# A change to a kernel

A Trainium2 kernel in raw Bass. Each change is traced through the code before it is run; then its result is given, and at the end why.

## The inputs

From the reference program:

~~~python
kernel_name = 'mk_adj_preln_d4_adj_512_a4b08d'
~~~

The reference program's inputs, by name, type and shape:

~~~text
x: float32 [2708, 512]
adj: float32 [2708, 2708]
L0_gnn_W: float32 [512, 512]
L0_gnn_a: float32 [1024, 1]
L0_gnn_wtrans: float32 [1024, 512]
L1_gnn_W: float32 [512, 512]
L1_gnn_a1: float32 [64, 8]
L1_gnn_a2: float32 [64, 8]
L1_gnn_a_ln: float32 [64]
L1_gnn_b_ln: float32 [64]
L2_gnn_W: float32 [512, 512]
L3_gnn_weight: float32 [512, 512]
L3_gnn_bias: float32 [512]
L3_gnn_node_w: float32 [512, 1]
L3_gnn_edge_w: float32 [512, 512]
~~~

## The kernel

This version passes the check below. Parts that the changes do not touch are left out, as marked.

~~~python
from contextlib import ExitStack
import concourse.bass as bass
from concourse import mybir
F32 = mybir.dt.float32
F16 = mybir.dt.float16
BF16 = mybir.dt.bfloat16
ALU = mybir.AluOpType
ACT = mybir.ActivationFunctionType
AXX = mybir.AxisListType.X
RMAX = bass.bass_isa.ReduceOp.max
RADD = bass.bass_isa.ReduceOp.add
P = 128
N = 2708
T = -(-N // P)
NP = T * P
LAST = N - (T - 1) * P
D = 512
KC = D // P
H = 8
DH = D // H
IB = T // 2
BW = 2 * P
BIG = 1e30
# ... lines 24 to 27 left out
CHUNKS = [(0, 2), (2, 4), (6, 6), (12, 6), (18, 4)]
def free(t):
    return t + 1
def done(t):
    return t + 3
def ds(start, size):
    return bass.ds(start, size)
def wait_count(eng, sem, count, gate):
    eng.wait_ge(sem, count)
    eng.sem_inc(gate, 1)
# ... lines 38 to 40 left out
    def sb(self, name, shape, dt=F32):
        return self.stack.enter_context(self.nc.sbuf_tensor(f"{self.prefix}_{name}", [P] + list(shape), dt))
    def ps(self, name, shape, dt=F32):
        return self.stack.enter_context(self.nc.psum_tensor(f"{self.prefix}_{name}", [P] + list(shape), dt))
    def sems(self, names):
        made = [self.nc.alloc_semaphore(f"{self.prefix}_{n}") for n in names.split()]
        self.semaphores += made
        return made
# ... lines 49 to 77 left out
    def step(t):
        for lead, stage in stages:
            if 0 <= t + lead < T:
                stage(t + lead, (t + lead) % 2)
# ... lines 82 to 86 left out
    for first, stop in zip(cuts, cuts[1:]):
# ... lines 88 to 98 left out
    dve.tensor_scalar(w_hi[:], w[:], WS, None, ALU.mult).then_inc(s["w_hi"], 1)
    dve.wait_ge(s["w_hi"], 1)
    dve.scalar_tensor_tensor(w_lo[:], w[:], WS, w_hi[:], ALU.mult, ALU.subtract).then_inc(s["w_lo"], 1)
# ... lines 102 to 105 left out
        last = pe.matmul(out, a_lo[:, k, :], b_hi[:, k, columns], start=False, stop=(k == KC - 1), skip_group_check=True)
    return last
def loop_tiles(eng, step):
    with eng.Fori(0, T - 1, 2) as t:
        for b in range(2):
            step(t + b, b)
class Chain:
    def __init__(self, dve, link, asked, answered):
        self.dve, self.link, self.asked, self.answered = dve, link, asked, answered
        self.steps = self.questions = 0
# ... lines 116 to 123 left out
    def scale(self, out, a, s1, op0=ALU.mult, s2=None, op1=ALU.bypass):
# ... lines 125 to 166 left out
    for n, (out, function, of, scale) in enumerate(questions):
        act.wait_ge(asked, n + 1)
        act.activation(out, of, function, scale=scale).then_inc(answered, 1)
def setup(nc, dram, keep):
    with ExitStack() as stack:
        kit = Kit(nc, stack, "setup")
# ... lines 173 to 175 left out
            def _(sp):
                sp.dma_start(keep["ident"][:], dram["ident"]).then_inc(loaded, 16)
                sp.wait_ge(loaded, 16)
            @block.vector
            def _(dve):
                dve.wait_ge(loaded, 16)
                dve.tensor_copy(keep["ident16"][:], keep["ident"][:]).then_inc(made, 1)
            @block.gpsimd
            def _(pool):
                pool.memset(keep["ones16"][:], 1.0).then_inc(made, 1)
                pool.wait_ge(made, 2)
        kit.close()
def prep0(nc, dram, keep):
    with ExitStack() as stack:
        kit = Kit(nc, stack, "p0")
        x_all, h = kit.sb("x_all", [T, D]), kit.sb("h", [2, D])
        hT_hi, hT_lo = kit.sb("hT_hi", [2, KC, P], F16), kit.sb("hT_lo", [2, KC, P], F16)
        NX = 2 * D + 2
        w = kit.sb("w", [KC, NX])
        w_hi, w_lo = kit.sb("w_hi", [KC, NX], F16), kit.sb("w_lo", [KC, NX], F16)
# ... lines 196 to 204 left out
        x_in = kit.sems(" ".join(f"x_in{c}" for c in range(len(CHUNKS))))
# ... lines 206 to 239 left out
                def finish(t, b):
                    act.wait_ge(prod_done, done(t))
                    act.activation(flat(z_hi[:, ds(t, 1), :]), main[:, b, :], ACT.Copy, scale=1 / WS).then_inc(z_hi_done, 1)
# ... lines 243 to 252 left out
                def transpose(t, b):
                    pe.wait_ge(h_ready, t + 1)
                    pe.wait_ge(lo_done, free(t))
                    for k in range(KC):
                        last = pe.transpose(tp[:, b, k, :], h[:, b, k * P:(k + 1) * P], keep["ident"][:])
                    last.then_inc(tp_ready, 1)
# ... lines 259 to 282 left out
                def add(t, b):
                    wait_count(pool, z_lo_done, done(t), gate)
                    for n, part in enumerate((z_hi, z_lo)):
                        if n == 1 or not isinstance(t, int) or t > 0:
                            wait_count(pool, zsum_made, 2 * t + n, gate)
                        pool.tensor_tensor(zsum[:], zsum[:], flat(part[:, ds(t, 1), :]), ALU.add).then_inc(zsum_made, 1)
# ... lines 289 to 307 left out
                def low(t, b):
                    dve.wait_ge(z_hi_done, t + 1)
                    dve.scalar_tensor_tensor(flat(z_lo[:, ds(t, 1), :]), main[:, b, :], 1 / WS, flat(z_hi[:, ds(t, 1), :]),
                                             ALU.mult, ALU.subtract).then_inc(z_lo_done, 1)
# ... lines 312 to 320 left out
def attention0(nc, dram, keep):
    with ExitStack() as stack:
        kit = Kit(nc, stack, "m0")
        HJ, UNITS, HN = T // 2, IB * T, NP // 2
        RR, RS, RE, RM, RP = 2, 3, 2, 3, 5
        at32 = kit.sb("at32", [2, HJ, BW])
        at16 = kit.sb("at16", [2, HJ, BW], F16)
        u_row, v_row, g_row = kit.sb("u_row", [2, BW]), kit.sb("v_row", [NP]), kit.sb("g_row", [2, 2, BW])
        a_rows, am, dropped = kit.sb("a_rows", [2, HN]), kit.sb("am", [2, HN], BF16), kit.sb("dropped", [HN], BF16)
        vx, top, sign, one = kit.sb("vx", [2, 2, 2]), kit.sb("top", [2, 2]), kit.sb("sign", [2, 2]), kit.sb("one", [1])
        s1, s2, g = kit.sb("s1", [2, 2]), kit.sb("s2", [2, 2]), kit.sb("g", [2, 2])
        negv, cd = kit.sb("negv", [T]), kit.sb("cd", [D])
        r, sc, e, pm = kit.sb("r", [RR, BW]), kit.sb("sc", [RS, 2, BW]), kit.sb("e", [RE, 2, BW]), kit.sb("pm", [RM, 2, BW])
# ... lines 334 to 336 left out
        acc = kit.ps("acc", [3, 2, D])
# ... lines 338 to 341 left out
        at_in, at16_ready, at16_out = (kit.sems(f"{n}0 {n}1") for n in ("at_in", "at16_ready", "at16_out"))
# ... lines 343 to 361 left out
                def load_mask(ib, half):
                    if ib > 0:
                        sp.wait_ge(pm_made, (ib - 1) * T + (half + 1) * HJ)
                        sp.wait_ge(at16_ready[half], ib)
                    sp.dma_start(at32[:, half], dram["adjT"][ib, :, js(half), :]).then_inc(at_in[half], 16)
# ... lines 367 to 377 left out
                def load_x(ib):
                    if ib > 0:
                        sp.wait_ge(x_out, 16 * ib)
                    sp.dma_start(x[:], x_blocks("x0")[ib]).then_inc(x_in, 16)
# ... lines 382 to 411 left out
            def _(pool):
                pool.memset(sign[:, 0, :], 1.0)
                pool.memset(sign[:, 1, :], -1.0)
                pool.memset(one[:], 1.0).then_inc(set_up, 1)
# ... lines 416 to 523 left out
                def low(m):
                    dve.wait_ge(hi_made, m + 1)
                    if m >= RP:
                        dve.wait_ge(p_used, m - RP + 1)
                    dve.tensor_tensor(p_lo[:, m % RP], pm[:, m % RM], p_hi[:, m % RP], ALU.subtract).then_inc(lo_made, 1)
# ... lines 529 to 552 left out
                def finish(ib):
                    dve.wait_ge(plus_made, ib + 1)
                    dve.wait_ge(elu_made, ib + 1)
                    dve.scalar_tensor_tensor(x[:], o[:], 1.0, x[:], ALU.min, ALU.add).then_inc(x_made, 1)
# ... lines 557 to 642 left out
                def sums(ib, j, q, s, lo):
                    part = (p_hi, p_lo)[lo][:, (ib * T + j) % RP, s, q * P:(q + 1) * P]
                    return pe.matmul(rowsum[:, ib % 2, 2 * q + s:2 * q + s + 1], part, ones[:, 0:1],
                                     start=(j == 0 and q == 0 and s == 0 and lo == 0), stop=(j == T - 1 and lo == 1), skip_group_check=True)
# ... lines 647 to 683 left out
def prep1(nc, dram, keep):
    with ExitStack() as stack:
        kit = Kit(nc, stack, "p1")
        x_all, h = kit.sb("x_all", [T, D]), kit.sb("h", [2, D])
        hT_hi, hT_lo = kit.sb("hT_hi", [2, KC, P], F16), kit.sb("hT_lo", [2, KC, P], F16)
        NX = D + 2 * H
        w = kit.sb("w", [KC, NX])
        w_hi, w_lo = kit.sb("w_hi", [KC, NX], F16), kit.sb("w_lo", [KC, NX], F16)
# ... lines 692 to 697 left out
        ss, at = kit.sb("ss", [H, T]), kit.sb("at", [2 * H, T])
# ... lines 699 to 705 left out
        x_in = kit.sems(" ".join(f"x_in{c}" for c in range(len(CHUNKS))))
# ... lines 707 to 732 left out
                def store(t, b):
                    sp.wait_ge(c_made, done(t))
                    sp.dma_start(dram["c1"].rearrange("(t p) d -> t p d", p=P)[ds(t, 1)].rearrange("o p d -> p (o d)"),
                                 c_out[:, b, :]).then_inc(c_stored[b], 16)
# ... lines 737 to 871 left out
STEEP = 2.0 ** 80
# ... lines 873 to 877 left out
        kit = Kit(nc, stack, "m1")
# ... lines 879 to 883 left out
        at = kit.sb("at", [IB, T, BW], F16)
# ... lines 885 to 896 left out
        acc = kit.ps("acc", [2, 4, 512])
        r, f1, f2, d1, d2, nv = (keep[n] for n in ("r1", "f1", "f2", "d1", "d2", "nv"))
        iso = keep["iso"]
        at_in, u_in, c_in, y_out = (kit.sems(n) for n in
                                    (" ".join(f"at_in{i}" for i in range(NB)), "u_in0 u_in1 u_in2", "c_in0 c_in1", "y_out0 y_out1"))
# ... lines 902 to 1172 left out
def prep2(nc, dram, keep):
    with ExitStack() as stack:
        kit = Kit(nc, stack, "p2")
# ... lines 1176 to 1178 left out
        w_hi, w_lo = kit.sb("w_hi", [KC, D], F16), kit.sb("w_lo", [KC, D], F16)
# ... lines 1180 to 1187 left out
        DUOS = T // 2
        GROUPS = [(0, 4), (4, 8), (12, 10)]
        y_in, x_in = (kit.sems(" ".join(f"{n}{d}" for d in range(DUOS))) for n in ("y_in", "x_in"))
# ... lines 1191 to 1199 left out
        hn, mn, t1, t2, ln, tt, ee, th, ga, co = (v[:, i, :] for i in range(10))
# ... lines 1201 to 1203 left out
        with nc.Block() as block:
# ... lines 1205 to 1219 left out
            def _(pool):
                pool.memset(one[:], 1.0).then_inc(one_made, 1)
            @block.scalar
            def _(act):
# ... lines 1224 to 1243 left out
                def finish(t):
# ... lines 1245 to 1248 left out
                    act.activation(sq[:, t % 2, 1, :], main[:, t % 2, :], ACT.Square, scale=1 / WS,
                                   accum_out=ssq[:, 1, t:t + 1]).then_inc(msq_made, 1)
# ... lines 1251 to 1286 left out
            def _(pe):
# ... lines 1288 to 1294 left out
                def products(t):
                    pe.wait_ge(lo_done, t + 1)
                    if t >= 2:
                        pe.wait_ge(msq_made, t - 1)
                    split_product(pe, main[:, t % 2, :], hT_hi[:, t % 2], hT_lo[:, t % 2], w_hi, w_lo, slice(0, D)).then_inc(prod_done, 1)
# ... lines 1300 to 1348 left out
                dve.tensor_scalar(w_hi[:], w[:], WS, None, ALU.mult).then_inc(s["w_hi"], 1)
                shift(0)
                dve.wait_ge(s["w_hi"], 1)
                dve.scalar_tensor_tensor(w_lo[:], w[:], WS, w_hi[:], ALU.mult, ALU.subtract).then_inc(s["w_lo"], 1)
# ... lines 1353 to 1413 left out
def midpoint2(nc, dram, keep):
    with ExitStack() as stack:
        kit = Kit(nc, stack, "m2")
        HJ = T // 2
        at = keep["at_first"]
# ... lines 1419 to 1421 left out
        hi = kit.ps("hi", [2, D])
        lo = kit.ps("lo", [2, D])
        small = kit.ps("small", [2, 512])
        xs_hi, xs_lo, gcol, factor = keep["xs_hi"], keep["xs_lo"], keep["gcol"], keep["factor"]
        at_in, r_out = kit.sems("at_in0 at_in1"), kit.sems("r_out0 r_out1")
# ... lines 1427 to 1435 left out
        with nc.Block() as block:
            @block.sync
            def _(sp):
# ... lines 1439 to 1446 left out
                def store(ib):
                    for q in range(2):
                        wait_count(sp, rel_made, 2 * ib + q + 1, gate)
                        sp.dma_start(dram["part2"].rearrange("(t p) d -> t p d", p=P)[ds(2 * ib + q, 1)].rearrange(
                            "o p d -> p (o d)"), rel[:, q, :]).then_inc(r_out[q], 16)
# ... lines 1452 to 1543 left out
def prep3(nc, dram, keep):
    with ExitStack() as stack:
        kit = Kit(nc, stack, "p3")
        x_all, h = kit.sb("x_all", [T, D]), kit.sb("h", [2, D])
        hT_hi, hT_lo = kit.sb("hT_hi", [2, KC, P], F16), kit.sb("hT_lo", [2, KC, P], F16)
        NX = 2 * D + 1
        w = kit.sb("w", [KC, NX])
        w_hi, w_lo = kit.sb("w_hi", [KC, NX], F16), kit.sb("w_lo", [KC, NX], F16)
# ... lines 1552 to 1560 left out
        s_hi, s_lo, e_hi, e_lo, node = (keep[n] for n in ("s_hi", "s_lo", "e_hi", "e_lo", "node"))
        x_in = kit.sems(" ".join(f"x_in{c}" for c in range(len(CHUNKS))))
# ... lines 1563 to 1570 left out
        with nc.Block() as block:
# ... lines 1572 to 1585 left out
                    sp.dma_start(tiles(dram["x3"])[:, t0:t0 + n, :], x_all[:, t0:t0 + n, :]).then_inc(x_out, 16)
                sp.wait_ge(x_out, 16 * len(CHUNKS))
            @block.gpsimd
            def _(pool):
                pool.wait_ge(m_made, 1)
                pool.partition_all_reduce(gmall, gm, P, RMAX).then_inc(m_all, 1)
                pool.wait_ge(answered, 1)
                pool.partition_all_reduce(gzall, gz, P, RADD).then_inc(z_all, 1)
            @block.scalar
            def _(act):
                def normalise(t, b):
                    act.wait_ge(s["nmr"], t + 1)
                    act.wait_ge(tp_ready, free(t))
                    act.activation(h[:, b, :], flat(x_all[:, ds(t, 1), :]), ACT.Relu,
                                   bias=nmr[:, b:b + 1], scale=rstd[:, b:b + 1]).then_inc(h_ready, 1)
# ... lines 1601 to 1604 left out
                def finish(t, b):
                    act.wait_ge(prod_done, done(t))
                    act.activation(flat(s_hi[:, ds(t, 1), :]), main[:, b, :], ACT.Copy, scale=1 / WS).then_inc(s_hi_made, 1)
                    act.activation(e_hi[:, :, ds(t * P, P)], edge[:, b], ACT.Copy, scale=1 / WS).then_inc(e_hi_made, 1)
                act.sem_inc(tp_ready, 2)
                pipeline(act, (2, high), (4, lambda t, b: root(act, t, b, std, s)), (3, normalise), (0, finish))
                act.wait_ge(asked, 1)
                act.activation(ne[:], nl[:], ACT.Exp, accum_out=gz).then_inc(answered, 1)
            @block.tensor
            def _(pe):
                def transpose(t, b):
                    pe.wait_ge(h_ready, t + 1)
                    pe.wait_ge(lo_done, free(t))
# ... lines 1618 to 1620 left out
                def products(t, b):
                    pe.wait_ge(lo_done, done(t))
                    pe.wait_ge(s_lo_done, free(t))
                    split_product(pe, main[:, b, :], hT_hi[:, b], hT_lo[:, b], w_hi, w_lo, slice(0, D))
                    pe.wait_ge(e_lo_done, free(t))
                    for m in range(KC):
                        of = slice(D + m * P, D + (m + 1) * P)
# ... lines 1628 to 1631 left out
                    pe.wait_ge(nl_done, done(t - 1))
                    split_product(pe, small[:, b, 0:1], hT_hi[:, b], hT_lo[:, b], w_hi, w_lo, slice(2 * D, NX)).then_inc(prod_done, 1)
                pipeline(pe, (2, transpose), (1, products),
                         before=[(-1, lambda: pe.wait_ge(s["w_lo"], 1))])
            @block.vector
            def _(dve):
# ... lines 1638 to 1640 left out
                def residual(c):
                    t0, n = CHUNKS[c]
                    dve.wait_ge(x_in[c], 16)
# ... lines 1644 to 1649 left out
                def split(t, b):
                    dve.wait_ge(hi_ready, t + 1)
                    dve.tensor_tensor(hT_lo[:, b], tp[:, b], hT_hi[:, b], ALU.subtract).then_inc(lo_done, 1)
                def dots(t, b):
                    dve.wait_ge(prod_done, done(t))
                    dve.tensor_scalar(nl[:, ds(t, 1)], small[:, b, 0:1], 1 / WS, None, ALU.mult).then_inc(nl_done, 1)
                def low(t, b):
                    dve.wait_ge(s_hi_made, t + 1)
                    dve.scalar_tensor_tensor(flat(s_lo[:, ds(t, 1), :]), main[:, b, :], 1 / WS, flat(s_hi[:, ds(t, 1), :]),
                                             ALU.mult, ALU.subtract).then_inc(s_lo_done, 1)
                    dve.wait_ge(e_hi_made, t + 1)
                    dve.scalar_tensor_tensor(e_lo[:, :, ds(t * P, P)], edge[:, b], 1 / WS, e_hi[:, :, ds(t * P, P)],
                                             ALU.mult, ALU.subtract).then_inc(e_lo_done, 1)
                here = residual
                pipeline(dve, (0, dots), (2, split), (5, lambda t, b: moments(dve, t, b, x_all, stats, mv, std, s, gate)),
                         (4, lambda t, b: shift(dve, t, b, mv, std, rstd, nmr, h_ready, s, gate)), (0, low),
                         before=[(-4, weights)] + [(t0 - 6, lambda c=c: here(c)) for c, (t0, n) in enumerate(CHUNKS)])
                dve.wait_ge(nl_done, done(T - 1))
                dve.wait_ge(v_in, 16)
                ch = Chain(dve, link, asked, answered)
                ch.scale(valid[:], valid[:], BIG, ALU.mult, -BIG, ALU.add)
                ch.pair(nl[:], nl[:], valid[:], ALU.add)
                dve.tensor_reduce(gm, nl[:], AXX, ALU.max).then_inc(m_made, 1)
                dve.wait_ge(m_all, 1)
                ch.scale(nl[:], nl[:], gmall, ALU.subtract)
                ch.ask()
                dve.wait_ge(z_all, 1)
                ch.invert(gzall, gzall)
                ch.scale(nl[:], keep["iso"][:], -1.0, ALU.mult, 1.0, ALU.add)
                ch.fused(node[:], ne[:], gzall, nl[:], ALU.mult, ALU.mult)
        kit.close()
# ... lines 1681 to 1881 stand in the diff
        kit = Kit(nc, stack, "keep")
        keep = {"ident": kit.sb("ident", [P]), "ident16": kit.sb("ident16", [P], F16),
                "ones16": kit.sb("ones16", [P], F16), "iso": kit.sb("iso", [T]), "factor": kit.sb("factor", [T])}
        setup(nc, dram, keep)
        with ExitStack() as layer:
            kit = Kit(nc, layer, "keep0")
            keep |= {"z_hi": kit.sb("z_hi", [T, 2 * D], F16), "z_lo": kit.sb("z_lo", [T, 2 * D], F16),
                     "uv": kit.sb("uv", [2, T]), "cs0": kit.sb("cs0", [2 * D]),
                     "v08": kit.sb("v08", [T]), "v02": kit.sb("v02", [T])}
            prep0(nc, dram, keep)
            attention0(nc, dram, keep)
        with ExitStack() as layer:
            kit = Kit(nc, layer, "keep1")
# ... lines 1895 to 1897 left out
        with ExitStack() as layer:
            kit = Kit(nc, layer, "keep2")
            keep |= {"xs_hi": kit.sb("xs_hi", [T, D], F16), "xs_lo": kit.sb("xs_lo", [T, D], F16), "gcol": kit.sb("gcol", [T, 3], F16),
                     "at_first": kit.sb("at_first", [2, T // 2, BW], F16)}
            prep2(nc, dram, keep)
            midpoint2(nc, dram, keep)
        with ExitStack() as layer:
            kit = Kit(nc, layer, "keep3")
            keep |= {n: kit.sb(n, [T, D], F16) for n in ("s_hi", "s_lo")}
            keep |= {n: kit.sb(n, [KC, NP], F16) for n in ("e_hi", "e_lo")}
            keep["node"] = kit.sb("node", [T])
            prep3(nc, dram, keep)
            attention3(nc, dram, keep)
def layouts(inputs):
    import numpy as np
    x, adj = np.asarray(inputs["x"]), np.asarray(inputs["adj"])
# ... lines 1914 to 1916 left out
    rows = np.zeros((NP, NP), f32)
# ... lines 1918 to 1941 left out
    dram = {name: nc.dram_tensor(name, a.shape, F32, kind="ExternalInput").ap() for name, a in arrays.items()}
    for name, shape in SCRATCH.items():
        dram[name] = nc.dram_tensor(name, shape, F16 if name == "at16" else F32).ap()
# ... lines 1945 to 1948 left out
~~~

## The check

Each version is built for the chip and then run in the instruction-level simulator with its race detector on. The run must end, and the outputs must be finite and agree with the reference within bounds. A version can fail by a data race, a semaphore race, a deadlock, NaN or inf, wrong values, a read of memory that it has not written, or a refusal by the build. The simulator fills memory that was never written with NaN and refuses most reads of bytes that still belong to an earlier tile.

## Change 1, to the kernel above

~~~diff
--- before.py
+++ after.py
@@ -1681,201 +1681,413 @@
 def attention3(nc, dram, keep):
     with ExitStack() as stack:
         kit = Kit(nc, stack, "m3")
-        EC = [(c * 512, min(512, NP - c * 512)) for c in range(-(-NP // 512))]
-        GROUPS = [(g, min(8, T - g)) for g in range(0, T, 8)]
-        a = kit.sb("a", [2, NP])
-        am = kit.sb("am", [2, NP], BF16)
-        em = kit.sb("em", [2, NP])
+        CW, SB, RL, RX = 512, 3, 3, 3
+        low = nc.dram_tensor("low3", (T, P, (T - 1) * P), F32).ap()
+        rows = lambda t: LAST if t == T - 1 else P
+        first = lambda t: t * P
+        EC = [[(n0, min(CW, N - n0)) for n0 in range(first(t), N, CW)] for t in range(T)]
+        BASE = [sum(len(EC[i]) for i in range(t)) for t in range(T + 1)]
+        GROUPS = [[(g, min(8, T - g)) for g in range(t, T, 8)] for t in range(T)]
+        GBASE = [sum(len(GROUPS[i]) for i in range(t)) for t in range(T + 1)]
+        a, at = kit.sb("a", [NP]), kit.sb("at", [T, P], F16)
+        am, em = kit.sb("am", [2, T, P], BF16), kit.sb("em", [2, T, P])
+        lw = kit.sb("lw", [RL, CW])
         w_hi, w_lo = kit.sb("w_hi", [NP], F16), kit.sb("w_lo", [NP], F16)
-        wT_hi, wT_lo = kit.sb("wT_hi", [T, P], F16), kit.sb("wT_lo", [T, P], F16)
-        mx, nm, rs, co = kit.sb("mx", [2, len(EC)]), kit.sb("nm", [2, 1]), kit.sb("rs", [2, 1]), kit.sb("co", [2, 1])
-        x, o, bias = kit.sb("x", [2, D]), kit.sb("o", [2, D]), kit.sb("bias", [D])
-        sc = kit.ps("sc", [4, 512])
+        wT_hi, wT_lo = kit.sb("wT_hi", [2, T, P], F16), kit.sb("wT_lo", [2, T, P], F16)
+        mm, nmb = kit.sb("mm", [4, P]), kit.sb("nmb", [P])
+        mx, nm, rs, co = kit.sb("mx", [2, 8]), kit.sb("nm", [2, 1]), kit.sb("rs", [2, 1]), kit.sb("co", [2, 1])
+        x, bias = kit.sb("x", [RX, D]), kit.sb("bias", [D])
+        sc = kit.ps("sc", [SB, CW])
         tw = kit.ps("tw", [2, 8, P], F16)
         acc = kit.ps("acc", [2, D])
+        misc = kit.ps("misc", [512])
         s_hi, s_lo, e_hi, e_lo, node = (keep[n] for n in ("s_hi", "s_lo", "e_hi", "e_lo", "node"))
-        a_in, x_in, out_done = kit.sems("a_in0 a_in1"), kit.sems("x_in0 x_in1"), kit.sems("out_done0 out_done1")
-        (bias_in, am_made, sc_made, sc_used, max_made, exp_made, hi_made, lo_made, t_hi, t_lo, wt_hi, wt_lo,
-         acc_made, acc_used, out_made, link, gate) = kit.sems(
-            "bias_in am_made sc_made sc_used max_made exp_made hi_made lo_made t_hi t_lo wt_hi wt_lo "
-            "acc_made acc_used out_made link gate")
-        NE, NG = len(EC), len(GROUPS)
-        AFTER = (0, 2, 4)
-        bank = lambda b, c: (NE * b + c) % 4
+        x_in, l_in, l_out, out_done = (kit.sems(" ".join(f"{n}{i}" for i in range(r)))
+                                       for n, r in (("x_in", RX), ("l_in", 2), ("l_out", RL), ("out_done", RX)))
+        (bias_in, a_in, at_in, am_made, tail_made, sc_made, tt_made, sc_used, maxt_made, lm_made, nm_made, nmb_made, mb_made, sub_made,
+         expu_made, hiu_made, expl_made, hil_made, lou_made, lol_made, t_hi, t_lo, wt_hi, wt_lo, rsum_made, added, tree,
+         link, acc_made, part_made, fin_made) = kit.sems(
+            "bias_in a_in at_in am_made tail_made sc_made tt_made sc_used maxt_made lm_made nm_made nmb_made mb_made sub_made "
+            "expu_made hiu_made expl_made hil_made lou_made lol_made t_hi t_lo wt_hi wt_lo rsum_made added tree "
+            "link acc_made part_made fin_made")
+        maxT, maxB, total = misc[:, 0:P], misc[:, P:2 * P], misc[:, 2 * P:2 * P + 1]
+        emf = em[:].rearrange("p b t c -> p b (t c)")
+        amf = am[:].rearrange("p b t c -> p b (t c)")
+        def beyond(t, c):
+            n0, n = EC[t][c]
+            return max(n0, first(t) + 2 * P), n0 + n
+        def pieces(t, c):
+            n0, n1 = beyond(t, c)
+            if n1 <= n0:
+                return []
+            full = (n1 - n0) // P
+            return ([(n0 // P, full, P)] if full else []) + ([(n0 // P + full, 1, n1 - n0 - full * P)] if n1 - n0 > full * P else [])
+        STORED = [(t, c) for t in range(T) for c in range(len(EC[t])) if pieces(t, c)]
+        SLOT = {tc: i % RL for i, tc in enumerate(STORED)}
+        def writes(slot, upto):
+            return 16 * sum(len(pieces(*tc)) for tc in upto if SLOT[tc] == slot)
+        def stored_until(t):
+            return [tc for tc in STORED if tc[0] <= t]
+        def earlier(t, c):
+            return STORED[:STORED.index((t, c))]
+        def after_chunk(t):
+            last = max(len(EC[t + 1]) - 1, 0)
+            return [min(2 * g, last) for g in range(len(GROUPS[t]))]
+        def lower(t):
+            return em[:, t % 2, 0:t, 0:rows(t)]
+        def tree_steps(t):
+            steps, n = [], t
+            if n >= 8:
+                steps.append((4, ("em", 0), ("em", 4)))
+                steps += [(min(4, n - k), ("mm", 0), ("em", k)) for k in range(8, n, 4)]
+                n = 4
+            elif n >= 2:
+                h = n // 2
+                steps.append((h, ("em", 0), ("em", h)))
+                if n % 2:
+                    steps.append((1, ("mm", 0), ("em", n - 1)))
+                n = h
+            while n > 1:
+                h = n // 2
+                steps.append((h, ("mm", 0), ("mm", h)))
+                if n % 2:
+                    steps.append((1, ("mm", 0), ("mm", n - 1)))
+                n = h
+            return steps
+        TREE = [0, 1]
+        for t in range(2, T):
+            TREE.append(TREE[-1] + len(tree_steps(t)))
         with nc.Block() as block:
             @block.sync
             def _(sp):
-                for ring in (am_made, max_made, acc_used, out_made, lo_made):
-                    sp.sem_inc(ring, 2)
-                sp.sem_inc(sc_used, 4)
-                for done_ in out_done:
-                    sp.sem_inc(done_, 16)
+                def load_mask(t):
+                    if t > 0:
+                        sp.wait_ge(am_made, t)
+                    r = rows(t)
+                    sp.dma_start(a[0:r, first(t):NP], dram["adj"][t * P:t * P + r, first(t):NP]).then_inc(a_in, 16)
+                    if t > 0:
+                        half = (t % 2) * P
+                        sp.dma_start(at[:, 0:t, 0:r], dram["at16"][t // 2, :, 0:t, half:half + r]).then_inc(at_in, 16)
+                def load_low(t):
+                    for slot in range(RL):
+                        sp.wait_ge(l_out[slot], writes(slot, stored_until(t - 2)))
+                    sp.wait_ge(lou_made, t - 1)
+                    if t >= 3:
+                        sp.wait_ge(lol_made, t - 2)
+                    r = rows(t)
+                    src = low[t].rearrange("p (k c) -> p k c", c=P)[:, 0:t - 1, 0:r]
+                    sp.dma_start(em[:, t % 2, 0:t - 1, 0:r], src).then_inc(l_in[t % 2], 16)
+                def store_low(t, c):
+                    if not pieces(t, c):
+                        return
+                    slot, n0 = SLOT[t, c], beyond(t, c)[0]
+                    sp.wait_ge(sc_used, BASE[t] + c + 1)
+                    for j, nj, w in pieces(t, c):
+                        src = lw[:, slot, j * P - n0:j * P - n0 + nj * w].rearrange("p (j c) -> p j c", c=w)
+                        sp.dma_start(low[j:j + nj, :, t * P:t * P + w].rearrange("j p c -> p j c"), src).then_inc(l_out[slot], 16)
+                def load_x(t):
+                    if t >= RX:
+                        sp.wait_ge(out_done[t % RX], 16 * (t // RX))
+                    sp.dma_start(x[:, t % RX, :], dram["x3"][t * P:(t + 1) * P, :]).then_inc(x_in[t % RX], 16)
+                def store(t):
+                    sp.wait_ge(fin_made, t + 1)
+                    sp.dma_start(dram["out"][t * P:t * P + rows(t), :], x[0:rows(t), t % RX, :]).then_inc(out_done[t % RX], 16)
+                load_mask(0)
                 sp.dma_start(bias[:], dram["bias3"].broadcast_to([P, D])).then_inc(bias_in, 16)
-                def load_mask(t, b):
-                    wait_count(sp, am_made, free(t), gate)
-                    sp.dma_start(a[:, b, :], dram["adj"].rearrange("(t p) n -> t p n", p=P)[ds(t, 1)].rearrange(
-                        "o p n -> p (o n)")).then_inc(a_in[b], 16)
-                def load_x(t, b):
-                    wait_count(sp, out_done[b], (t - b) * 8 + 16, gate)
-                    sp.dma_start(x[:, b, :], dram["x3"].rearrange("(t p) d -> t p d", p=P)[ds(t, 1)].rearrange(
-                        "o p d -> p (o d)")).then_inc(x_in[b], 16)
-                def store(t, b):
-                    wait_count(sp, out_made, done(t), gate)
-                    rows = LAST if isinstance(t, int) and t == T - 1 else P
-                    sp.dma_start(dram["out"][ds(t * P, rows), :], x[0:rows, b, :]).then_inc(out_done[b], 16)
-                for t in range(2):
-                    load_mask(t, t)
-                    load_x(t, t)
-                load_mask(2, 0)
-                with sp.Fori(3, T - 1, 2) as t:
-                    for b in range(2):
-                        load_mask(t + b, 1 - b)
-                        store(t + b - 3, b)
-                        load_x(t + b - 1, b)
-                load_mask(T - 1, 1)
-                store(T - 4, 0)
-                load_x(T - 2, 0)
-                store(T - 3, 1)
-                load_x(T - 1, 1)
-                store(T - 2, 0)
-                store(T - 1, 1)
-                for done_ in out_done:
-                    sp.wait_ge(done_, 16 * (T // 2 + 1))
+                load_mask(1)
+                load_x(0)
+                load_x(1)
+                for c in range(len(EC[0])):
+                    store_low(0, c)
+                load_mask(2)
+                for t in range(T):
+                    if t + 2 < T:
+                        load_low(t + 2)
+                        load_x(t + 2)
+                    if t + 3 < T:
+                        load_mask(t + 3)
+                    for c in range(len(EC[t + 1]) if t + 1 < T else 0):
+                        store_low(t + 1, c)
+                    if t > 0:
+                        store(t - 1)
+                store(T - 1)
+                for i, out in enumerate(out_done):
+                    sp.wait_ge(out, 16 * len(range(i, T, RX)))
+            @block.gpsimd
+            def _(pool):
+                pool.memset(w_hi[:, N:NP], 0.0)
+                pool.memset(w_lo[:, N:NP], 0.0).then_inc(tail_made, 1)
             @block.tensor
             def _(pe):
-                def chunk(t, b, c):
-                    n0, n = EC[c]
-                    pe.wait_ge(sc_used, t * NE + c + 1)
+                def chunk(t, c):
+                    n0, n = EC[t][c]
+                    q, r = BASE[t] + c, rows(t)
+                    if q >= SB:
+                        pe.wait_ge(sc_used, q - SB + 1)
                     for k in range(KC):
-                        for i, (l, r) in enumerate(((e_hi, e_hi), (e_hi, e_lo), (e_lo, e_hi))):
-                            last = pe.matmul(sc[:, bank(b, c), 0:n], l[:, k, ds(t * P, P)], r[:, k, n0:n0 + n],
+                        for i, (l, m) in enumerate(((e_hi, e_hi), (e_hi, e_lo), (e_lo, e_hi))):
+                            last = pe.matmul(sc[0:r, q % SB, 0:n], l[:, k, t * P:t * P + r], m[:, k, n0:n0 + n],
                                              start=(k == 0 and i == 0), stop=(k == KC - 1 and i == 2))
                     last.then_inc(sc_made, 1)
                 def transposes(t, g):
-                    j0, nj = GROUPS[g]
+                    j0, nj = GROUPS[t][g]
+                    r, q = rows(t), GBASE[t] + g
                     if g == 0:
-                        pe.wait_ge(lo_made, done(t))
+                        pe.wait_ge(lou_made, t + 1)
                     for part, half, made, moved in ((w_hi, 0, t_hi, wt_hi), (w_lo, 1, t_lo, wt_lo)):
-                        if not (isinstance(t, int) and t == 0 and g == 0):
-                            pe.wait_ge(moved, t * NG + g)
+                        if q > 0:
+                            pe.wait_ge(moved, q)
                         for j in range(nj):
-                            last = pe.transpose(tw[:, half, j, :], part[:, (j0 + j) * P:(j0 + j + 1) * P], keep["ident16"][:])
+                            last = pe.transpose(tw[:, half, j, 0:r], part[0:r, (j0 + j) * P:(j0 + j + 1) * P], keep["ident16"][0:r, 0:r])
                         last.then_inc(made, 1)
-                def products(t, b):
-                    pe.wait_ge(acc_used, free(t))
-                    for g, (j0, nj) in enumerate(GROUPS):
-                        pe.wait_ge(wt_hi, t * NG + g + 1)
-                        pe.wait_ge(wt_lo, t * NG + g + 1)
-                        for j in range(j0, j0 + nj):
-                            pe.matmul(acc[:, b, :], wT_hi[:, j, :], s_hi[:, j, :], start=(j == 0), stop=False)
-                            pe.matmul(acc[:, b, :], wT_hi[:, j, :], s_lo[:, j, :], start=False, stop=False)
-                            last = pe.matmul(acc[:, b, :], wT_lo[:, j, :], s_hi[:, j, :], start=False, stop=(j == T - 1))
+                def sums(t):
+                    pe.wait_ge(hil_made, t)
+                    pe.wait_ge(lol_made, t)
+                    r = rows(t)
+                    for k in range(t):
+                        pe.matmul(total[0:r], wT_hi[:, t % 2, k, 0:r], keep["ones16"][:, 0:1], start=(k == 0), stop=False,
+                                  skip_group_check=True)
+                        last = pe.matmul(total[0:r], wT_lo[:, t % 2, k, 0:r], keep["ones16"][:, 0:1], start=False, stop=(k == t - 1),
+                                         skip_group_check=True)
+                    last.then_inc(rsum_made, 1)
+                def turn_max(t):
+                    pe.wait_ge(tree, TREE[t])
+                    pe.transpose(maxT[0:rows(t), :], mm[:, 0, 0:rows(t)], keep["ident"][:]).then_inc(maxt_made, 1)
+                def spread_max(t):
+                    pe.wait_ge(nmb_made, t)
+                    pe.transpose(maxB[:, 0:rows(t)], nmb[0:rows(t), :], keep["ident"][0:rows(t), 0:rows(t)]).then_inc(mb_made, 1)
+                def products(t):
+                    r, b = rows(t), t % 2
+                    if t >= 2:
+                        pe.wait_ge(part_made, t - 1)
+                    for k in range(T):
+                        if k >= t:
+                            j0s = [j0 for j0, nj in GROUPS[t]]
+                            if k in j0s:
+                                pe.wait_ge(wt_hi, GBASE[t] + j0s.index(k) + 1)
+                                pe.wait_ge(wt_lo, GBASE[t] + j0s.index(k) + 1)
+                        pe.matmul(acc[0:r, b, :], wT_hi[:, b, k, 0:r], s_hi[:, k, :], start=(k == 0), stop=False)
+                        pe.matmul(acc[0:r, b, :], wT_hi[:, b, k, 0:r], s_lo[:, k, :], start=False, stop=False)
+                        last = pe.matmul(acc[0:r, b, :], wT_lo[:, b, k, 0:r], s_hi[:, k, :], start=False, stop=(k == T - 1))
+                        if k == SPREAD_AT and t + 1 < T:
+                            spread_max(t + 1)
                     last.then_inc(acc_made, 1)
-                def step(t, b):
-                    for c in range(NE):
-                        chunk(t + 1, 1 - b, c)
-                        if c in AFTER:
-                            transposes(t, AFTER.index(c))
-                    products(t, b)
-                for c in range(NE):
-                    chunk(0, 0, c)
-                with pe.Fori(0, T - 2, 2) as t:
-                    for b in range(2):
-                        step(t + b, b)
-                step(T - 2, 0)
-                for g in range(NG):
-                    transposes(T - 1, g)
-                products(T - 1, 1)
+                SPREAD_AT = 4
+                for c in range(len(EC[0])):
+                    chunk(0, c)
+                pe.wait_ge(tail_made, 1)
+                for t in range(T):
+                    if t + 1 < T:
+                        for c in range(len(EC[t + 1])):
+                            chunk(t + 1, c)
+                            for g, at_c in enumerate(after_chunk(t)):
+                                if at_c == c:
+                                    transposes(t, g)
+                    else:
+                        transposes(t, 0)
+                    if t > 0:
+                        sums(t)
+                    if t + 1 < T:
+                        turn_max(t + 1)
+                    products(t)
             @block.vector
             def _(dve):
+                links = [0]
+                def linked(ins):
+                    links[0] += 1
+                    ins.then_inc(link, 1)
+                    dve.wait_ge(link, links[0])
+                def upper(t, c):
+                    n0, n = EC[t][c]
+                    q, r, b = BASE[t] + c, rows(t), t % 2
+                    if c == 0:
+                        dve.wait_ge(am_made, t + 1)
+                        if t >= 2:
+                            dve.wait_ge(lou_made, t - 1)
+                            dve.wait_ge(nm_made, t - 1)
+                    dve.wait_ge(sc_made, q + 1)
+                    dve.tensor_tensor_reduce(emf[0:r, b, n0:n0 + n], sc[0:r, q % SB, 0:n], amf[0:r, b, n0:n0 + n], 1.0, -3e38,
+                                             ALU.add, ALU.max, mx[0:r, b, c + 1:c + 2]).then_inc(tt_made, 1)
+                def move(t, g):
+                    j0, nj = GROUPS[t][g]
+                    r = rows(t)
+                    dve.wait_ge(t_lo, GBASE[t] + g + 1)
+                    if g == 0 and t >= 2:
+                        dve.wait_ge(acc_made, t - 1)
+                    dve.tensor_copy(wT_lo[:, t % 2, j0:j0 + nj, 0:r], tw[:, 1, 0:nj, 0:r]).then_inc(wt_lo, 1)
+                def add_mask(t):
+                    dve.wait_ge(am_made, t + 1)
+                    dve.wait_ge(sc_used, BASE[t - 1] + 1)
+                    if t >= 2:
+                        dve.wait_ge(l_in[t % 2], 16 * (t // 2))
+                    dve.tensor_tensor(lower(t), lower(t), am[:, t % 2, 0:t, 0:rows(t)], ALU.add).then_inc(added, 1)
+                def lower_max(t):
+                    r = rows(t)
+                    dve.wait_ge(added, t)
+                    if t >= 2:
+                        dve.wait_ge(maxt_made, t - 1)
+                    if t == 1:
+                        dve.tensor_copy(mm[:, 0, 0:r], em[:, 1, 0, 0:r]).then_inc(tree, 1)
+                    of = {"em": em[:, t % 2], "mm": mm[:]}
+                    for i, (n, (s0, k0), (s1, k1)) in enumerate(tree_steps(t)):
+                        if i > 0:
+                            dve.wait_ge(tree, TREE[t - 1] + i)
+                        dve.tensor_tensor(mm[:, 0:n, 0:r], of[s0][:, k0:k0 + n, 0:r], of[s1][:, k1:k1 + n, 0:r], ALU.max).then_inc(tree, 1)
+                def row_max(t):
+                    r, b = rows(t), t % 2
+                    if t >= 2:
+                        dve.wait_ge(expu_made, t - 1)
+                    if t > 0:
+                        dve.wait_ge(maxt_made, t)
+                        dve.tensor_reduce(mx[0:r, b, 0:1], maxT[0:r, :], AXX, ALU.max).then_inc(lm_made, 1)
+                        dve.wait_ge(lm_made, t)
+                    dve.wait_ge(tt_made, BASE[t + 1])
+                    dve.tensor_reduce(nm[0:r, b, :], mx[0:r, b, (0 if t > 0 else 1):1 + len(EC[t])], AXX, ALU.max, negate=True).then_inc(nm_made, 1)
+                def row_copies(t):
+                    r, b = rows(t), t % 2
+                    dve.wait_ge(nm_made, t + 1)
+                    if t >= 2:
+                        dve.wait_ge(mb_made, t - 1)
+                    dve.tensor_copy(nmb[0:r, :], nm[0:r, b, :].broadcast_to([r, P])).then_inc(nmb_made, 1)
+                def weight(t):
+                    r, b = rows(t), t % 2
+                    if t >= 2:
+                        dve.wait_ge(part_made, t - 1)
+                    dve.wait_ge(expu_made, t + 1)
+                    if t > 0:
+                        dve.wait_ge(rsum_made, t)
+                        dve.wait_ge(maxt_made, min(t + 1, T - 1))
+                        linked(dve.tensor_tensor(rs[0:r, b, :], rs[0:r, b, :], total[0:r], ALU.add))
+                    linked(dve.reciprocal(co[0:r, b, :], rs[0:r, b, :]))
+                    linked(dve.tensor_tensor(co[0:r, b, :], co[0:r, b, :], node[0:r, t:t + 1], ALU.mult))
+                def subtract(t):
+                    r = rows(t)
+                    dve.wait_ge(mb_made, t)
+                    dve.wait_ge(tree, TREE[t])
+                    dve.tensor_tensor(lower(t), lower(t), maxB[:, 0:r].unsqueeze(1).broadcast_to([P, t, r]), ALU.add).then_inc(sub_made, 1)
+                def low_upper(t):
+                    r, b, n0 = rows(t), t % 2, first(t)
+                    dve.wait_ge(hiu_made, t + 1)
+                    dve.tensor_tensor(w_lo[0:r, n0:N], emf[0:r, b, n0:N], w_hi[0:r, n0:N], ALU.subtract).then_inc(lou_made, 1)
+                def low_lower(t):
+                    b, r = t % 2, rows(t)
+                    dve.wait_ge(hil_made, t)
+                    dve.tensor_tensor(wT_lo[:, b, 0:t, 0:r], lower(t), wT_hi[:, b, 0:t, 0:r], ALU.subtract).then_inc(lol_made, 1)
+                def finish(t):
+                    r, b, i = rows(t), t % 2, t % RX
+                    dve.wait_ge(x_in[i], 16 * (t // RX + 1))
+                    dve.wait_ge(acc_made, t + 1)
+                    dve.scalar_tensor_tensor(x[0:r, i, :], acc[0:r, b, :], co[0:r, b, :], x[0:r, i, :], ALU.mult, ALU.add).then_inc(part_made, 1)
+                    dve.wait_ge(part_made, t + 1)
+                    dve.tensor_tensor(x[0:r, i, :], x[0:r, i, :], bias[0:r, :], ALU.add).then_inc(fin_made, 1)
                 dve.wait_ge(bias_in, 16)
-                def chunk_max(t, b, c):
-                    n0, n = EC[c]
-                    if c == 0:
-                        dve.wait_ge(am_made, done(t))
-                        dve.wait_ge(lo_made, free(t))
-                    wait_count(dve, sc_made, t * NE + c + 1, gate)
-                    dve.tensor_tensor_reduce(em[:, b, n0:n0 + n], sc[:, bank(b, c), 0:n], am[:, b, n0:n0 + n], 1.0, -3e38,
-                                             ALU.add, ALU.max, mx[:, b, c:c + 1]).then_inc(sc_used, 1)
-                def row_max(t, b):
-                    dve.wait_ge(sc_used, (t + 1) * NE + 4)
-                    dve.tensor_reduce(nm[:, b, :], mx[:, b, :], AXX, ALU.max, negate=True).then_inc(max_made, 1)
-                def low(t, b):
-                    dve.wait_ge(hi_made, t + 1)
-                    dve.tensor_tensor(w_lo[:], em[:, b, :], w_hi[:], ALU.subtract).then_inc(lo_made, 1)
-                def move(t, g):
-                    j0, nj = GROUPS[g]
-                    dve.wait_ge(t_lo, t * NG + g + 1)
-                    if g == 0 and not (isinstance(t, int) and t == 0):
-                        dve.wait_ge(acc_made, t)
-                    dve.tensor_copy(wT_lo[:, j0:j0 + nj, :], tw[:, 1, 0:nj, :]).then_inc(wt_lo, 1)
-                def finish(t, b):
-                    dve.wait_ge(exp_made, t + 1)
-                    dve.reciprocal(co[:, b, :], rs[:, b, :]).then_inc(link, 1)
-                    dve.wait_ge(link, 2 * t + 1)
-                    dve.tensor_tensor(co[:, b, :], co[:, b, :], node[:, ds(t, 1)], ALU.mult).then_inc(link, 1)
-                    dve.wait_ge(link, 2 * t + 2)
-                    dve.wait_ge(acc_made, t + 1)
-                    dve.wait_ge(out_made, free(t))
-                    dve.scalar_tensor_tensor(o[:, b, :], acc[:, b, :], co[:, b, :], bias[:], ALU.mult, ALU.add).then_inc(acc_used, 1)
-                def step(t, b, first=False):
-                    low(t, b)
-                    for c in range(NE):
-                        chunk_max(t + 1, 1 - b, c)
-                        if c in AFTER:
-                            move(t, AFTER.index(c))
-                        if c == 1 and not first:
-                            finish(t - 1, 1 - b)
-                    row_max(t + 1, 1 - b)
-                for c in range(NE):
-                    chunk_max(0, 0, c)
-                row_max(0, 0)
-                step(0, 0, True)
-                with dve.Fori(1, T - 2, 2) as t:
-                    for b in range(2):
-                        step(t + b, 1 - b)
-                low(T - 1, 1)
-                finish(T - 2, 0)
-                for g in range(NG):
-                    move(T - 1, g)
-                finish(T - 1, 1)
+                for c in range(len(EC[0])):
+                    upper(0, c)
+                row_max(0)
+                add_mask(1)
+                lower_max(1)
+                low_upper(0)
+                for t in range(T):
+                    if t + 1 < T:
+                        for c in range(len(EC[t + 1])):
+                            upper(t + 1, c)
+                            for g, at_c in enumerate(after_chunk(t)):
+                                if at_c == c:
+                                    move(t, g)
+                            if c == 0 and t > 0:
+                                finish(t - 1)
+                        weight(t)
+                        row_max(t + 1)
+                        row_copies(t + 1)
+                        subtract(t + 1)
+                        low_upper(t + 1)
+                        if t + 2 < T:
+                            add_mask(t + 2)
+                            lower_max(t + 2)
+                        low_lower(t + 1)
+                    else:
+                        move(t, 0)
+                        finish(t - 1)
+                        weight(t)
+                        finish(t)
             @block.scalar
             def _(act):
-                def mask(t, b):
-                    act.wait_ge(a_in[b], (t - b) * 8 + 16)
-                    act.wait_ge(max_made, free(t))
-                    act.activation(am[:, b, :], a[:, b, :], ACT.Copy, scale=BIG, bias=-BIG).then_inc(am_made, 1)
-                def softmax(t, b):
-                    act.wait_ge(max_made, done(t))
-                    act.activation(em[:, b, :], em[:, b, :], ACT.Exp, bias=nm[:, b, :], accum_out=rs[:, b, :]).then_inc(exp_made, 1)
-                    act.wait_ge(exp_made, t + 1)
-                    if not (isinstance(t, int) and t == 0):
-                        act.wait_ge(t_hi, t * NG)
-                        act.wait_ge(t_lo, t * NG)
-                    act.activation(w_hi[:], em[:, b, :], ACT.Copy).then_inc(hi_made, 1)
-                def move(t, b):
-                    for g, (j0, nj) in enumerate(GROUPS):
-                        act.wait_ge(t_hi, t * NG + g + 1)
-                        if g == 0 and not (isinstance(t, int) and t == 0):
-                            act.wait_ge(acc_made, t)
-                        act.activation(wT_hi[:, j0:j0 + nj, :], tw[:, 0, 0:nj, :], ACT.Copy).then_inc(wt_hi, 1)
-                mask(0, 0)
-                mask(1, 1)
-                with act.Fori(0, T - 3, 2) as t:
-                    for b in range(2):
-                        softmax(t + b, b)
-                        mask(t + b + 2, b)
-                        move(t + b, b)
-                for t in (T - 2, T - 1):
-                    softmax(t, t % 2)
-                    move(t, t % 2)
-            @block.gpsimd
-            def _(pool):
-                def add(t, b):
-                    pool.wait_ge(x_in[b], (t - b) * 8 + 16)
-                    pool.wait_ge(acc_used, done(t))
-                    pool.tensor_tensor(x[:, b, :], x[:, b, :], o[:, b, :], ALU.add).then_inc(out_made, 1)
-                loop_tiles(pool, add)
+                def mask(t):
+                    r, b, n0 = rows(t), t % 2, first(t)
+                    act.wait_ge(a_in, 16 * (t + 1))
+                    if t >= 2:
+                        act.wait_ge(tt_made, BASE[t - 1])
+                        if t >= 3:
+                            act.wait_ge(added, t - 2)
+                    last = act.activation(amf[0:r, b, n0:NP], a[0:r, n0:NP], ACT.Copy, scale=BIG, bias=-BIG)
+                    if t > 0:
+                        act.wait_ge(at_in, 16 * t)
+                        last = act.activation(am[:, b, 0:t, 0:r], at[:, 0:t, 0:r], ACT.Copy, scale=BIG, bias=-BIG)
+                    last.then_inc(am_made, 1)
+                def evacuate(t, c):
+                    n0, n = EC[t][c]
+                    q = BASE[t] + c
+                    act.wait_ge(tt_made, q + 1)
+                    last = None
+                    if pieces(t, c):
+                        lo, hi = beyond(t, c)
+                        slot = SLOT[t, c]
+                        before = writes(slot, earlier(t, c))
+                        if before:
+                            act.wait_ge(l_out[slot], before)
+                        last = act.activation(lw[:, slot, 0:hi - lo], sc[:, q % SB, lo - n0:hi - n0], ACT.Copy)
+                    if c == 0 and t + 1 < T:
+                        r = rows(t + 1)
+                        if t >= 1:
+                            act.wait_ge(lou_made, t)
+                            if t >= 2:
+                                act.wait_ge(lol_made, t - 1)
+                        last = act.activation(em[:, (t + 1) % 2, t, 0:r], sc[:, q % SB, P:P + r], ACT.Copy)
+                    if last is not None:
+                        last.then_inc(sc_used, 1)
+                def exp_upper(t):
+                    r, b, n0 = rows(t), t % 2, first(t)
+                    act.wait_ge(nm_made, t + 1)
+                    act.activation(emf[0:r, b, n0:N], emf[0:r, b, n0:N], ACT.Exp, bias=nm[0:r, b, :], accum_out=rs[0:r, b, :]).then_inc(expu_made, 1)
+                    act.wait_ge(expu_made, t + 1)
+                    if t > 0:
+                        act.wait_ge(t_hi, GBASE[t])
+                        act.wait_ge(t_lo, GBASE[t])
+                    act.activation(w_hi[0:r, n0:N], emf[0:r, b, n0:N], ACT.Copy).then_inc(hiu_made, 1)
+                def exp_lower(t):
+                    r, b = rows(t), t % 2
+                    act.wait_ge(sub_made, t)
+                    act.activation(lower(t), lower(t), ACT.Exp).then_inc(expl_made, 1)
+                    act.wait_ge(expl_made, t)
+                    if t >= 2:
+                        act.wait_ge(acc_made, t - 1)
+                    act.activation(wT_hi[:, b, 0:t, 0:r], lower(t), ACT.Copy).then_inc(hil_made, 1)
+                def move(t, g):
+                    j0, nj = GROUPS[t][g]
+                    r = rows(t)
+                    act.wait_ge(t_hi, GBASE[t] + g + 1)
+                    if g == 0 and t >= 2:
+                        act.wait_ge(acc_made, t - 1)
+                    act.activation(wT_hi[:, t % 2, j0:j0 + nj, 0:r], tw[:, 0, 0:nj, 0:r], ACT.Copy).then_inc(wt_hi, 1)
+                mask(0)
+                for c in range(len(EC[0])):
+                    evacuate(0, c)
+                    if c == 0:
+                        mask(1)
+                exp_upper(0)
+                for t in range(T):
+                    if t + 1 < T:
+                        for c in range(len(EC[t + 1])):
+                            evacuate(t + 1, c)
+                            for g, at_c in enumerate(after_chunk(t)):
+                                if at_c == c:
+                                    move(t, g)
+                            if c == 0 and t + 2 < T:
+                                mask(t + 2)
+                        exp_upper(t + 1)
+                        exp_lower(t + 1)
+                    else:
+                        move(t, 0)
         kit.close()
 def build(nc, dram):
     with ExitStack() as stack:
~~~

### Trace

Step 1. Hunk inventory. The only hunk rewrites `attention3`.
- Buffers: `a` and `at` become single; `am` and `em` become [2, T, P]; `lw` has RL=3 slots; `wT_hi` and `wT_lo` get two slots; `mm` and `nmb` are new; `x` becomes RX=3 slots; `o` goes.
- DRAM: a scratch tensor `low3` is added.
- PSUM: `sc` [3,512], `tw`, `acc` and a new `misc` holding `maxT`, `maxB` and `total`.
- Semaphores: the set is renamed, and the initial `sem_inc` credits (`out_done` by 16, `sc_used` by 4, and others) are removed.
- Engines: all five streams are rewritten as Python-unrolled loops over t=0..21. Pool keeps only the tail memsets.

Step 2. Space. T=22, NP=2816, LAST=20. PSUM is 3 banks for `sc`, 2 for `tw` (8·128·2 = 2048 bytes per half), 2 for `acc` and 1 for `misc`, so 8 in all.
SBUF per partition in m3: 11264 + 5632 + 11264 + 22528 + 6144 + 11264 + 22528 + 2560 + about 88 + 8192 ≈ 101.5 thousand bytes. The keeps add about 91.4 thousand. The total is near 188 KiB against about 208 KiB usable, so it fits.

Step 3. Does the conditional increment in `evacuate` break the `sc_used` count? `if last is not None` skips only when `pieces` is empty and the copy for c=0 is absent.
For c≥1 the chunk begins at 128t+512 or later, past `first(t) + 2 * P`, so `pieces` is non-empty. For c=0 and t≤20 the `em` copy runs. Only t=21 skips, and that is the final q, which no `pe.wait_ge(sc_used, q - SB + 1)` or `store_low` needs. The count holds.

Step 4. `misc` shares one bank between TensorE writes and VectorE reads; can they overlap? The Trainium skill's PSUM page makes any same-bank, same-quadrant overlap an error.
`weight(t)` reads `total` after `rsum_made` t and `maxt_made` t+1, so `turn_max(t+1)` has finished. `spread_max(t+1)` waits `nmb_made` t+1, which follows `row_max` on VectorE. `subtract` waits `mb_made`. `sums(t+1)` waits `hil_made`, which follows `sub_made`. These waits alternate the two engines.
The `total` group is not interrupted by a transpose, so its bits survive.

Step 5. `em` slot reuse. `load_low(2)` writes em[:,0,0:1], which was block 0 of tile 0. It waits `lou_made` 1, so `low_upper(0)` has read it. `evacuate(1,0)` writes em[:,0,1,:] after `act.wait_ge(lou_made, t)` with t=1.
`upper(2,0)` waits `lou_made` 1 and `nm_made` 1. For `am`, `mask(t)` waits `tt_made` BASE[t-1] and `added` t-2. These are ordered.

Step 6. First reads. w_hi[:, N:NP] comes from Pool, and TensorE waits `tail_made` before any transpose. low3[2] block 0 is written by `store_low(0,0)`, and `load_low(2)` waits the `l_out` totals for tiles ≤0. For t=1, `lower(1)` comes from `evacuate(0,0)`, which `sc_used` 1 covers. No unwritten read shows here.

Step 7. The removed credits: which new waits depended on them? `load_x` now has no credit and guards itself:
`if t >= RX: sp.wait_ge(out_done[t % RX], 16 * (t // RX))`.
For t=0, 1, 2 there is no wait. For t=3 it needs out_done[0] ≥ 16. Only `store(t)` increments `out_done`, through `.then_inc(out_done[t % RX], 16)`, so out_done[0] first reaches 16 from `store(0)`.

Step 8. Where is `store(0)` on the sync queue? Both calls sit in one in-order stream:
`for t in range(T): if t + 2 < T: load_low(t + 2); load_x(t + 2) ... if t > 0: store(t - 1)`.
- Prologue: masks 0 and 1, x 0 and 1, the `store_low(0, c)` calls, mask 2. No `store`.
- Trip t=0: `load_low(2)`, `load_x(2)` without a wait, `load_mask(3)`, `store_low(1, c)`; `if t > 0` is false, so no `store`.
- Trip t=1: `load_low(3)`, then `load_x(3)`, which waits out_done[0] ≥ 16. `store(0)` is the last statement of this same trip, behind the wait.

The sync engine would have to pass the wait in order to issue the DMA that satisfies it. Could another engine issue it? No other stream increments `out_done`, and with the credits gone it begins at 0 after allocation. The kernel cannot get past this point.

Step 9. Do the streams get as far as that wait, and does anything resolve it? `load_low(3)` needs the `l_out` totals for tiles ≤1, already issued, then `lou_made` 2 and `lol_made` 1. VectorE produces both in its trip 0, through `low_upper(1)` and `low_lower(1)`.
`low_lower(1)` needs `hil_made` 1, which needs `subtract(1)`, which needs `mb_made` 1 from `products(0)` at k=4. That needs `nmb_made` 1 from `row_copies(1)`. In turn `weight(0)` and `row_max(1)` need `maxt_made` 1, issued before `products(0)`. The chain is satisfiable, so the sync engine reaches `load_x(3)` and stops.
`load_mask(4)` sits behind it, so ScalarE stalls at `mask(4)` on `a_in` 80, and the rest follow. A middle trip shows the same shape: at t=10 `load_x(12)` waits out_done[0] ≥ 64, whose fourth store is `store(9)`, at the end of trip 10.

Step 10. Could a build refusal or a race come first? Operands start at partition 0, VectorE takes one PSUM input per instruction, Pool touches no PSUM, and 42 semaphores are asked for here. The `Kit.close` body is left out, so the total in use is not counted.
`tensor_tensor_reduce`, `negate` and fp32 transposes already appear in the printed code. In trips 0 and 1, `l_out` waits are for exact sums of issued stores, and `mm` is guarded by `maxt_made` and `tree`. Nothing earlier stands out.

Step 11. Weighing. The self-blocking order of `load_x(t + 2)` before `store(t - 1)` with RX=3 slots is certain on every schedule. It is met at tile 3, before any output row is stored. A race or wrong value would need a fault in the first two trips, and none was found. The forecast is a hang on the sync queue at `out_done0`.

Verdict before the run: it deadlocks (chance of passing: 3 in 100).

### Result

The version deadlocked.

~~~text
DeadlockException: Deadlock detected!
simulate(): machine quiescent with 7 timeline(s) still parked — deadlock:
  Core 0: SP waits for an instruction of its own.
  The program has branches, so an instruction said to be still to come may never run.
  Core 0: SP is stuck at I-29659 (DMACopy, kernel.py:1791): m3_out_done0 (Sem108) is 0 and must be >= 16. SP I-29675 (DMACopy, kernel.py:1794) would add 16, but comes 9 instructions after this wait, on the same engine; 7 more instructions would add to it.
  Core 0: PL is stuck at I-35726 (EventSemaphore, just before kernel.py:50): barrier_Pool_Activation_PE_DVE_SP_gather (Sem96) is 0 and must be >= 4. SP I-35723 (Drain, just after kernel.py:1794) would add 1, but comes 204 instructions after I-29659, where SP is stuck; 7 more instructions would add to it.
  Core 0: ACT is stuck at I-35071 (Activation, kernel.py:2038): m3_l_out0 (Sem105) is 64 and must be >= 80. SP I-29664 (DMACopy, kernel.py:1787) would add 16, but comes 3 instructions after I-29659, where SP is stuck; 22 more instructions would add to it.
  Core 0: DVE is stuck at I-33844 (TensorTensor, kernel.py:1971): m3_hiu_made (Sem126) is 2 and must be >= 3. ACT I-35082 (Activation, kernel.py:2056) would add 1, but comes 6 instructions after I-35071, where ACT is stuck; 19 more instructions would add to it.
  Core 0: PE is stuck at I-30497 (EventSemaphore, just before kernel.py:1869): m3_wt_hi (Sem133) is 5 and must be >= 6. ACT I-35076 (Activation, kernel.py:2071) would add 1, but comes 3 instructions after I-35071, where ACT is stuck; 36 more instructions would add to it.
~~~

## Trying a fix

Steps 7 and 8 found this fault: `m3_out_done0` stays 0 below 16 because SP waits in `load_x(3)` nine instructions ahead of its own DMA in `store(0)`. A repair must put `store(t - 1)` before `load_x(t + 2)`; the other stalls in the message follow.

~~~diff
--- before.py
+++ after.py
@@ -1804,5 +1804,4 @@
                     if t + 2 < T:
                         load_low(t + 2)
-                        load_x(t + 2)
                     if t + 3 < T:
                         load_mask(t + 3)
@@ -1811,4 +1810,6 @@
                     if t > 0:
                         store(t - 1)
+                    if t + 2 < T:
+                        load_x(t + 2)
                 store(T - 1)
                 for i, out in enumerate(out_done):
~~~

`store(t - 1)` needs `finish(t - 1)`, which uses an `x` tile loaded in an earlier trip, so the wait in `load_x(t + 2)` becomes satisfiable. `finish(t + 2)` comes three VectorE trips later than `load_x(t + 2)` is queued. Counts and space are unchanged. The risk is a second fault in tiles the hang hid, perhaps in `misc` or the `low3` round trip; recounting their waits shows none, so passing is likelier. Chance of passing: 77 in 100.

The patched version passed the check.

The run confirms that with `load_x(t + 2)` issued after `store(t - 1)` every wait is met, including those the hang hid; the patched version was not run on a chip. The patch cures the fault. The two hunks are one move, tested together, and RX=3 stays. It gives up the early issue of the `x` load, now behind the `store_low` calls. Moving `store(t - 1)` up was not tried.

The forecast's "loaded in an earlier trip" is false for tiles 0 and 1, whose `x` comes from the prologue. Its "three VectorE trips later" is two for the last tile, since `load_x(21)` is queued in trip 19 and `finish(21)` runs in trip 21. Its "must" is too strict: with `RX` at 4, `load_x(t + 2)` would wait for `store(t - 2)`, which is issued one trip earlier; that was not run.

## Why change 1 failed

The rule comes from the code and the message: one engine's stream cannot pass its own wait, so the `store` that frees a slot must be issued ahead of the load that reuses it. Before the change, `store(t + b - 3, b)` stood before `load_x(t + b - 1, b)`, and the initial credit of 16 covered each slot's first load. A chip would hang too (not run).

The trace in hindsight. The forecast was right; steps 7 and 8 decided it.

Some details are false. Step 9, "ScalarE stalls at `mask(4)` on `a_in` 80": it stops earlier, in `evacuate(2, 3)`, on `l_out0`. Slot 0 has four one-piece stores, (0,0), (0,3), (1,0) and (1,3), and the fifth, `store_low(2, 0)`, is also behind the blocked load. Step 9, "`weight(0)` and `row_max(1)` need `maxt_made` 1": `weight(0)` skips that wait under `if t > 0`; only `row_max(1)` has it. Step 1, "`a` and `at` become single" and "Pool keeps only the tail memsets": the old `attention3` had no `at` and no memsets, so both are new. Step 1, "all five streams are rewritten as Python-unrolled loops": the Pool stream has no loop, only two memsets. Step 10, "`l_out` waits are for exact sums of issued stores": the sums are exact, but in trip 1 `evacuate(2, 3)` waits for a store that SP never issued. None of these affects the cause.

Recounted and right: 42 semaphores, about 188 KiB, and `out_done[0]` ≥ 64 in `load_x(12)`.

Step 10 left the total semaphore use open because `Kit.close` is not printed; the build succeeded, which settles it. The patched version also passed beyond the first two trips, to which step 10 had limited its check of the `l_out` waits.

To carry over. When a rewrite of a ring of buffers changes the order of its loads and stores, its depth or its initial credits, list the loads and stores that share one engine in issue order over the reuse of each slot, and check that the store that frees the slot is issued before the load that waits for it.
